# A change to a kernel

A Trainium2 kernel in raw Bass. Each change is traced through the code before it is run; then its result is given, and at the end why.

## The inputs

From the reference program:

~~~python
kernel_name = 'mk_gnn_preln_d4_gnn_r8_7ad552'
~~~

The reference program's inputs, by name, type and shape:

~~~text
x: float32 [12500, 48]
src: int32 [212500]
dst: int32 [212500]
edge_attr_40: float32 [212500, 40]
edge_weight: float32 [212500]
edge_weight1: float32 [212500, 1]
node_type_119: int32 [12500]
node_vec: float32 [12500]
L1_gnn_W1: float32 [48, 40]
L1_gnn_b1: float32 [48]
L1_gnn_W2: float32 [48, 48]
L1_gnn_b2: float32 [48]
L1_gnn_emb: float32 [119, 32]
L1_gnn_adaptW: float32 [32, 32]
L1_gnn_gamma: float32 [48]
L1_gnn_beta: float32 [48]
~~~

## The kernel

This version passes the check below. Parts that the changes do not touch are left out, as marked.

~~~python
import concourse.bass as bass
from concourse import mybir
from contextlib import ExitStack
N = 12500
C = 48
E = 212500
R = 40
NEL = 119
GE = 32
P = 128
NB_BITS = 7
NB = -(-N // P)
NPAD = NB * P
NBW = NB + 2
G = 4
RING = 4
GB = 2 * RING
U = G * GB
NG = -(-E // (P * U)) * GB
T = NG * G
TURNS = NG // GB
GS = 4
QS = NG // GS
GW = G * P
AHEAD = 3
DEPTH = GB
LEAD = DEPTH - 2
TI = T + LEAD * G
PARTS = 3
C0 = C + GE
CS = C + 1
CT = C + 2
K = 4
TRASH = NPAD
NR = NPAD + P
CLEARS = 24
CLEARED = NR // CLEARS
CLEARED_P = 66
CUTOFF = 6.0
LN_EPS = 1e-5
BIG = 2.0 ** 100
LAYERS = 2
ZB = 7
ZR = 3
PI = 3.141592653589793
def gnn_kernel(nc, x, dst_cols, src_cols, dst_rows, src_rows, w_cols, logit_cols, logit_rows,
# ... lines 47 to 51 left out
    ALU = mybir.AluOpType
    ACT = mybir.ActivationFunctionType
    X_AXIS = mybir.AxisListType.X
    ds = bass.ds
    with ExitStack() as ctx:
        def sb(name, shape, dt=f32):
            return ctx.enter_context(nc.sbuf_tensor(name, shape, dt))
        def sem(name):
            return ctx.enter_context(nc.semaphore(name))
        def dram(name, shape, dt=f32):
            return nc.dram_tensor(name, shape, dt, kind="Internal").ap()
# ... lines 63 to 94 left out
        idx = sb("idx", [P, DEPTH * G], i32)
# ... lines 96 to 118 left out
        def ps(name, shape):
            return ctx.enter_context(nc.psum_tensor(name, shape, f32))
        psum_acc = ctx.enter_context(nc.psum_tensor("psum_acc", [P, 2, 512], f32))
# ... lines 122 to 134 left out
        ring = tbl_flat[:, 0:DEPTH * G * CS].rearrange("p (s c) -> p s c", c=CS)
# ... lines 136 to 146 left out
        def by_partition(t, c):
            return t.rearrange("(p b) c -> p b c", p=P)[:, :, c[0]:c[1]]
        def layernorm_relu(link, nv, s_var, s_std, turn, src, dst, mul=None, room=None, made=None):
            squares = scratch[:, 0:NB * C].rearrange("p (b c) -> p b c", c=C) if room is None else room
            step = NB if room is None else NB // 2
# ... lines 152 to 159 left out
            nv.tensor_scalar(v, v, 1.0 / C, LN_EPS, ALU.mult, ALU.add).then_inc(s_var, 1)
            nv.wait_ge(s_std, turn + 1)
            link(nv.reciprocal(r, stat[:, 3, :]))
            if mul is None:
# ... lines 164 to 178 left out
        def centre(link, nv, s_centred, src, dst):
            s = stat[:, 0, :]
            for b in halves:
                link(nv.tensor_reduce(out=s[:, b], in_=src[:, b, :], axis=X_AXIS, op=ALU.add))
                link(nv.tensor_scalar(s[:, b], s[:, b], 1.0 / C, None, ALU.mult))
                nv.tensor_tensor(dst[:, b, :], src[:, b, :], spread(s, b), ALU.subtract).then_inc(s_centred, 1)
        def variance(link, nv, s_squared, s_var, turn, squares):
            v = stat[:, 1, :]
            for r, b in enumerate(halves):
                nv.wait_ge(s_squared, 2 * turn + r + 1)
                link(nv.tensor_reduce(out=v[:, b], in_=squares[:, b, :], axis=X_AXIS, op=ALU.add))
            nv.tensor_scalar(v, v, 1.0 / C, LN_EPS, ALU.mult, ALU.add).then_inc(s_var, 1)
        def square(act, s_centred, s_squared, turn, dst, squares):
            for r, b in enumerate(halves):
                act.wait_ge(s_centred, 2 * turn + r + 1)
                nc.scalar.activation(squares[:, b, :], dst[:, b, :], ACT.Square).then_inc(s_squared, 1)
        def split(link, to, x, left):
# ... lines 196 to 198 left out
            link(nv.tensor_tensor(to[:, :, 2, :], left, to[:, :, 1, :], ALU.subtract))
        def std(act, s_var, s_std, turn):
            act.wait_ge(s_var, turn + 1)
            nc.scalar.activation(stat[:, 3, :], stat[:, 1, :], ACT.Sqrt).then_inc(s_std, 1)
        def chain(eng, name):
# ... lines 204 to 227 left out
        ZT = NB // ZB
        with nc.Block() as block:
            @block.sync
            def _(sp):
                sp.dma_start(int_a, src_cols).then_inc(s_ints, 16)
                sp.dma_start(int_b, dst_cols).then_inc(s_ints, 16)
                sp.dma_start(dr_i, dst_rows.rearrange("(q j) e -> q (j e)", j=GS)).then_inc(s_rowints, 16)
                sp.dma_start(sr_i, src_rows.rearrange("(q j) e -> q (j e)", j=GS)).then_inc(s_rowints, 16)
                sp.dma_start(w[:, 0:T], w_cols).then_inc(s_w, 16)
                sp.dma_start(nodes[:, :, :].rearrange("p b c -> p (b c)"), x).then_inc(s_x, 16)
                sp.dma_start(lg[:, 0:T], logit_cols).then_inc(s_lg, 16)
                sp.wait_ge(s_srowd, 1)
                for k in range(2):
                    sp.dma_start(rows16_dram[k].rearrange("(q j) e -> q (j e)", j=GS), rows16[:, k, :]).then_inc(s_srowout, 16)
                sp.wait_ge(s_ranged, 1)
                sp.dma_start(ranges_dram, idx[0:QS, 0:2 * GS]).then_inc(s_rangeout, 16)
                sp.wait_ge(s_rangeout, 16)
                sp.dma_start(ranges[0:1, :], ranges_dram.rearrange("q j -> (q j)").unsqueeze(0)).then_inc(s_rangein, 16)
                sp.wait_ge(s_rangein, 16)
                sp.wait_ge(s_srowout, 32)
                sp.wait_ge(s_lg, 16)
            @block.gpsimd
            def _(pool):
                nc.gpsimd.iota(iota[:, :], pattern=[[1, NBW * P]], base=0, channel_multiplier=0).then_inc(s_consts, 1)
                nc.gpsimd.memset(lower[:, :], 1.0).then_inc(s_consts, 1)
                pool.wait_ge(s_consts, 2)
                nc.gpsimd.affine_select(out=lower[:, :], in_=lower[:, :], compare_op=ALU.is_gt, fill=0.0,
                                        base=0, pattern=[[-1, P]], channel_multiplier=1).then_inc(s_consts, 1)
            @block.scalar
            def _(act):
                act.dma_start(multc[:, :], mult).then_inc(s_small, 16)
                act.dma_start(gammab[:, :], gamma.partition_broadcast(P)).then_inc(s_small, 16)
                act.dma_start(betab[:, :], beta.partition_broadcast(P)).then_inc(s_small, 16)
                act.dma_start(w1s[:, :], w1_t).then_inc(s_small, 16)
                act.dma_start(b1s[:, :], b1).then_inc(s_small, 16)
                act.dma_start(w2s[:, :], w2e).then_inc(s_small, 16)
                act.dma_start(ea[:, 0:GE], emb).then_inc(s_small, 16)
                act.dma_start(embts[:, :], emb_t).then_inc(s_small, 16)
                act.dma_start(adapts[:, :], adapt_t).then_inc(s_small, 16)
                act.wait_ge(s_small, 9 * 16)
            @block.vector
            def _(dve):
                link = chain(dve, "s_setup_chain")
                nv.memset(zeros[:, :], 0.0)
                nv.memset(segmax[:, :], -BIG)
                for columns in (srow, dstf, w, lg):
                    nv.memset(columns[:, T:TI], 0.0)
                nv.memset(hid[:, :, :], 1.0)
                nv.memset(gate[:, :, :, :], 1.0)
                nv.memset(adaptg[:, :], 0.0)
                dve.wait_ge(s_ints, 32)
                nv.tensor_copy(dstf[:, 0:T], int_b)
                link(nv.tensor_scalar(int_c, int_a, NB_BITS, None, ALU.logical_shift_right))
                link(nv.tensor_scalar(int_a, int_a, P - 1, None, ALU.bitwise_and))
                link(nv.scalar_tensor_tensor(out=srow[:, 0:T], in0=int_a, scalar=float(NB), in1=int_c, op0=ALU.mult, op1=ALU.add))
                dve.wait_ge(s_rowints, 32)
                tmp = scratch[0:QS, 0:GS * GW].bitcast(i32)
                link(nv.tensor_scalar(tmp, sr_i, NB_BITS, None, ALU.logical_shift_right))
                link(nv.tensor_scalar(sr_i, sr_i, P - 1, None, ALU.bitwise_and))
                nv.tensor_copy(rows16[:, 0, :], dr_i)
                nv.scalar_tensor_tensor(out=rows16[:, 1, :], in0=sr_i, scalar=float(NB),
                                        in1=tmp, op0=ALU.mult, op1=ALU.add).then_inc(s_srowd, 1)
                d4 = dr_i.rearrange("q (j e) -> q j e", j=GS)
                lo = wk_i[0:QS, 0:GS]
                hi = wk_i[0:QS, GS:2 * GS]
                link(nv.tensor_reduce(out=lo, in_=d4, axis=X_AXIS, op=ALU.min))
                link(nv.tensor_reduce(out=hi, in_=d4, axis=X_AXIS, op=ALU.max))
                link(nv.tensor_scalar(lo, lo, NB_BITS, None, ALU.logical_shift_right))
                link(nv.tensor_scalar(hi, hi, NB_BITS, None, ALU.logical_shift_right))
                pairs = idx[0:QS, 0:2 * GS].rearrange("q (j k) -> q j k", k=2)
                link(nv.tensor_copy(pairs[:, :, 0], lo))
                link(nv.tensor_scalar(pairs[:, :, 1], hi, 1.0, None, ALU.add))
                nv.memset(stat[:, 3, 1:2], 0.0).then_inc(s_ranged, 1)
        with nc.Block() as block:
            @block.sync
            def _(sp):
                sp.wait_ge(s_zout, ZT)
                sp.dma_start(by_partition(table0, (C, C0)), embst).then_inc(s_embout, 16)
                for k in range(2):
                    sp.wait_ge(s_h0, k + 1)
                    sp.dma_start(by_partition(table0, (0, C))[:, k * NB // 2:(k + 1) * NB // 2, :],
                                 h[:, k * NB // 2:(k + 1) * NB // 2, :]).then_inc(s_table0, 16)
                sp.wait_ge(s_table0, 32)
                sp.wait_ge(s_embout, 16)
            @block.gpsimd
            def _(pool):
                nc.gpsimd.iota(int_a[:, 0:1], pattern=[[0, 1]], base=0, channel_multiplier=1).then_inc(s_consts, 1)
                nc.gpsimd.iota(int_a[:, 1:1 + NBW], pattern=[[P, NBW]], base=0, channel_multiplier=1).then_inc(s_consts, 1)
                nc.gpsimd.iota(int_a[:, 1 + NBW:2 + NBW], pattern=[[0, 1]], base=TRASH, channel_multiplier=1).then_inc(s_consts, 1)
                pool.wait_ge(s_typec, 1)
                for q in range(ZT):
                    pool.wait_ge(s_zin[q % ZR], 16 * (q // ZR + 1))
                    if q >= 2:
                        pool.wait_ge(s_zmm, q - 1)
                    nc.gpsimd.tensor_scalar(zhot[:, q % 2, :], zc[:, q % ZR, :], typec[0:NEL, 0:1], None,
                                            ALU.is_equal).then_inc(s_zhot, 1)
            @block.vector
            def _(dve):
                link = chain(dve, "s_const_chain")
                dve.wait_ge(s_consts, 6)
                nv.tensor_copy(typec[:, :], int_a[:, 0:1]).then_inc(s_typec, 1)
                dve.wait_ge(s_eamm, 1)
                link(nv.tensor_copy(node[:, :], int_a[:, 1:1 + NBW]))
                link(nv.tensor_copy(trash[:, :], int_a[:, 1 + NBW:2 + NBW]))
                link(nv.tensor_scalar(far[:, :], node[:, :], -BIG, None, ALU.mult))
                nv.tensor_copy(ea[:, GE:2 * GE], psum_mlp[0][0:NEL, 0:GE]).then_inc(s_ea, 1)
                room = tbl_flat[:, 0:NB // 2 * C].rearrange("p (b c) -> p b c", c=C)
                layernorm_relu(link, nv, s_var, s_std, 0, nodes[:, :, :], h[:, :, :], room=room, made=s_h0)
                a, b = int_a.bitcast(f32), int_b
                k12 = 2 * CUTOFF
                link(nv.tensor_scalar(a, w[:, 0:T], -1.0, None, ALU.mult))
                link(nv.tensor_tensor(a, a, w[:, 0:T], ALU.max))
                link(nv.tensor_scalar(b, a, 1.0 / k12, None, ALU.mult))
                link(nv.scalar_tensor_tensor(out=a, in0=b, scalar=-k12, in1=a, op0=ALU.mult, op1=ALU.add))
                c = cw[:, :]
                link(nv.tensor_scalar(c, a, -1.0, None, ALU.mult))
                link(nv.tensor_tensor(a, a, c, ALU.max))
                link(nv.tensor_scalar(c, a, -1.0, k12, ALU.mult, ALU.add))
                link(nv.tensor_tensor(a, a, c, ALU.min))
                nv.tensor_scalar(a, a, -PI / CUTOFF, PI / 2, ALU.mult, ALU.add).then_inc(s_sinin, 1)
                dve.wait_ge(s_sin, 1)
                link(nv.tensor_scalar(c, c, 0.5, 0.5, ALU.mult, ALU.add))
                link(nv.scalar_tensor_tensor(out=c, in0=w[:, 0:T], scalar=CUTOFF, in1=c, op0=ALU.is_lt, op1=ALU.mult))
                dve.wait_ge(s_zout, ZT)
                dve.wait_ge(s_embout, 16)
                link(nv.memset(embq[:, NB:NBW, :, :], 0.0))
                split(link, embq[:, 0:NB, :, :], embq32, scratch[:, 0:NB * GE].rearrange("p (b c) -> p b c", c=GE))
            @block.tensor
            def _(pe):
                nc.tensor.matmul(psum_mlp[0][0:NEL, 0:GE], embts[:, :], adapts[:, :], start=True, stop=True).then_inc(s_eamm, 1)
                pe.wait_ge(s_ea, 1)
                for q in range(ZT):
                    pe.wait_ge(s_zhot, q + 1)
                    if q >= 2:
                        pe.wait_ge(s_zout, q - 1)
                    for b in range(ZB):
                        last = nc.tensor.matmul(psum_exp[q % 2][:, b * 2 * GE:(b + 1) * 2 * GE],
                                                zhot[:, q % 2, b * P:(b + 1) * P], ea[:, :], start=True, stop=True)
                    last.then_inc(s_zmm, 1)
            @block.scalar
            def _(act):
                for q in range(min(ZR, ZT)):
                    act.dma_start(zc[:, q, :], type_row[0, q * ZB * P:(q + 1) * ZB * P].partition_broadcast(NEL)).then_inc(s_zin[q], 16)
                for q in range(ZT):
                    if q == ZT - 2:
                        act.wait_ge(s_sinin, 1)
                        nc.scalar.activation(cw[:, :], int_a.bitcast(f32), ACT.Sin).then_inc(s_sin, 1)
                    act.wait_ge(s_zmm, q + 1)
                    pv = psum_exp[q % 2][:, 0:ZB * 2 * GE].rearrange("p (b c) -> p b c", c=2 * GE)
                    nc.scalar.copy(embst[:, q * ZB:(q + 1) * ZB, :], pv[:, :, 0:GE])
                    nc.scalar.copy(embq32[:, q * ZB:(q + 1) * ZB, :], pv[:, :, GE:2 * GE]).then_inc(s_zout, 1)
                    if q == 5:
                        std(act, s_var, s_std, 0)
                    if q + ZR < ZT:
                        act.dma_start(zc[:, q % ZR, :], type_row[0, (q + ZR) * ZB * P:(q + ZR + 1) * ZB * P].partition_broadcast(NEL)).then_inc(s_zin[q % ZR], 16)
        s_rows = [sem(f"s_rows{j}") for j in range(RING)]
        s_prod32 = sem("s_prod32")
        s_part0 = sem("s_part0")
        s_rest = sem("s_rest")
        s_part1 = sem("s_part1")
        s_part2 = sem("s_part2")
        s_hot = sem("s_hot")
        s_mm = sem("s_mm")
        s_added = sem("s_added")
        s_onet = sem("s_onet")
        s_exp = sem("s_exp")
        s_pen = sem("s_pen")
        s_wmax = sem("s_wmax")
        s_maxed = sem("s_maxed")
        s_closed = sem("s_closed")
        s_seen = sem("s_seen")
        s_landed_rows = [sem(f"s_landed_rows{j}") for j in range(DEPTH)]
        s_spread = sem("s_spread")
        s_picked = sem("s_picked")
        s_kept = sem("s_kept")
        wn_dve = nc.vector.alloc_register("dve_window")
        wn_act = nc.scalar.alloc_register("act_window")
        wn_pe = nc.tensor.alloc_register("pe_window")
        before_dve = nc.vector.alloc_register("dve_block_before")
        room_dve = nc.vector.alloc_register("dve_room")
        range_regs = {e: [e.alloc_register(f"range{k}_{n}") for k in range(2 * GB)]
                      for n, e in (("dve", nc.vector), ("pe", nc.tensor), ("act", nc.scalar))}
        def load_ranges(eng, i):
            regs = range_regs[eng]
            eng.load(regs, ranges[0:1, ds(i * (2 * GB), 2 * GB)])
            return [(eng.snap(regs[2 * j], min_val=0, max_val=NB - 1), eng.snap(regs[2 * j + 1], min_val=1, max_val=NB))
                    for j in range(GB)]
        def first_pass(name, src_table, cols, weights):
            s_idx = sem(name + "_idx")
            s_free = sem(name + "_free")
            s_clear = sem(name + "_clear")
            s_zero = sem(name + "_zero")
            s_cleared = sem(name + "_cleared")
            s_bcast = [sem(f"{name}_bcast{r}") for r in range(2)]
            s_attr = [sem(f"{name}_attr{r}") for r in range(2)]
            s_mlp1 = sem(name + "_mlp1")
            s_hid = sem(name + "_hid")
            s_hidout = [sem(f"{name}_hidout{r}") for r in range(2)]
            width = src_table.shape[1]
            with nc.Block() as block:
                @block.gpsimd
                def _(pool):
                    def gather(g, j):
                        pool.wait_ge(s_idx, g + 1)
                        pool.sem_inc(s_seen, 1)
                        for u in range(j % RING * G, (j % RING + 1) * G):
                            pool.indirect_dma_start(
                                out=rows[:, u, 0:width], out_offset=None, in_=src_table,
                                in_offset=bass.IndirectOffsetOnAxis(ap=idx[:, u:u + 1], axis=0)).then_inc(s_rows[j % RING], 16)
                    with pool.Fori(0, TURNS) as i:
                        for j in range(GB):
                            gather(i * GB + j, j)
                    gather(NG, NG)
                @block.sync
                def _(sp):
                    for r in range(2):
                        sp.sem_inc(s_hidout[r], 16)
                    sp.wait_ge(s_zero, 1)
                    def store_hidden(g, par):
                        sp.wait_ge(s_hid, g + 3)
                        sp.sem_inc(s_seen, 1)
                        sp.dma_start(hid_dram[:, ds(g * GW, GW)], hid[0:C, par, :]).then_inc(s_hidout[par], 16)
                    def load_pair(i, peeled):
                        for j in range(2):
                            sp.wait_ge(s_mlp1, i * 2 + (j + 1))
                            sp.sem_inc(s_seen, 1)
                            sp.dma_start(attr[j % 2], attr_t[:, ds((i * 2 + j) * GW, GW)]).then_inc(s_attr[j % 2], 16)
                            sp.wait_ge(s_free, i * 2 + (j + RING - 1))
                            sp.sem_inc(s_seen, 1)
                            sp.dma_start(drow[:, j % 2, :], rows16_dram[0, ds(i * 2 + j, 1), :].squeeze(0).partition_broadcast(P)).then_inc(s_bcast[j % 2], 16)
                            sp.dma_start(lrow[:, j % 2, :], logit_rows[ds(i * 2 + j, 1), :].squeeze(0).partition_broadcast(P)).then_inc(s_bcast[j % 2], 16)
                            if j >= 2 or not peeled:
                                store_hidden(i * 2 + (j - 2), j % 2)
                    load_pair(0, True)
                    for c in range(K):
                        with sp.Fori(1 + c * CLEARS, 1 + (c + 1) * CLEARS) as i:
                            load_pair(i, False)
                            sp.dma_start(sums[c][ds((i - (1 + c * CLEARS)) * CLEARED, CLEARED), :].rearrange("(p r) c -> p (r c)", p=CLEARED_P),
                                         clear).then_inc(s_cleared, 16)
                    with sp.Fori(1 + K * CLEARS, NG // 2) as i:
                        load_pair(i, False)
                    for g in (NG - 2, NG - 1):
                        store_hidden(g, g % 2)
                    for r in range(2):
                        sp.wait_ge(s_hidout[r], 16 + 16 * NG // 2)
                    sp.wait_ge(s_cleared, K * CLEARS * 16)
                @block.scalar
                def _(act):
                    def stage(slot, column):
                        nc.scalar.copy(idx[:, slot * G:(slot + 1) * G], srow[:, ds(column, G)]).then_inc(s_idx, 1)
                    def part0(g, par):
                        act.wait_ge(s_prod32, g + 1)
                        act.sem_inc(s_seen, 1)
                        nc.scalar.copy(parts[:, par, :, 0, 0:cols], prod[:, par, :, 0:cols]).then_inc(s_part0, 1)
                    def part1(g, par):
                        act.wait_ge(s_rest, g + 1)
                        act.sem_inc(s_seen, 1)
                        nc.scalar.copy(parts[:, par, :, 1, 0:cols], rest[:, :, 0:cols]).then_inc(s_part1, 1)
                    def weigh(i, j):
                        act.wait_ge(s_rows[j % RING], i * (GB // RING * 16 * G) + (j // RING + 1) * 16 * G)
                        act.sem_inc(s_seen, 1)
                        for u in range(G):
                            last = nc.scalar.activation(prod[:, j % 2, u, 0:cols], rows[:, j % RING * G + u, 0:cols], ACT.Copy,
                                                        scale=weights[:, ds(i * U + (j * G + u), 1)])
                        last.then_inc(s_prod32, 1)
# ... lines 493 to 527 left out
                def _(dve):
# ... lines 529 to 536 left out
                    def leave(g, par):
                        dve.wait_ge(s_part0, g + 1)
                        nv.tensor_tensor(rest[:, :, 0:cols], prod[:, par, :, 0:cols], parts[:, par, :, 0, 0:cols], ALU.subtract).then_inc(s_rest, 1)
                    def part2(g, par):
                        dve.wait_ge(s_part1, g + 1)
                        nv.tensor_tensor(parts[:, par, :, 2, 0:cols], rest[:, :, 0:cols], parts[:, par, :, 1, 0:cols], ALU.subtract).then_inc(s_part2, 1)
                    leave(0, 0)
                    with dve.Fori(0, TURNS) as i:
                        spans = load_ranges(dve, i)
                        for j in range(GB):
# ... lines 547 to 549 left out
                            dve.sem_inc(s_seen, 1)
                            with dve.Fori(*spans[j]) as k:
                                win = dve.snap(wn_dve)
                                nv.tensor_tensor(onehot[:, :, :], iota[:, ds(k * P, P)].unsqueeze(1).to_broadcast([P, G, P]),
# ... lines 554 to 556 left out
                                dve.sem_inc(s_seen, 1)
                                nv.tensor_scalar(onet[:, :], drow[:, j % 2, :], node[:, ds(k, 1)], None, ALU.is_equal).then_inc(s_onet, 1)
                                dve.wait_ge(s_pen, win)
                                dve.wait_ge(s_maxed, win)
# ... lines 561 to 564 left out
                                dve.wait_ge(s_mm, win)
                                nv.tensor_tensor(acc[:, ds(k, 1), 0:cols].rearrange("p b c -> p (b c)"), acc[:, ds(k, 1), 0:cols].rearrange("p b c -> p (b c)"),
                                                 psum_acc[:, 0, 0:cols], ALU.add).then_inc(s_added, 1)
                                dve.wait_ge(s_wmax, win)
                                nv.tensor_tensor(segmax[:, ds(k, 1)], segmax[:, ds(k, 1)], wmax[:, :],
# ... lines 570 to 576 left out
                                                               scalar=0.0, op0=ALU.mult, op1=ALU.add,
                                                               accum_out=adaptg[:, u:u + 1])
                            last.then_inc(s_free, 1)
                @block.tensor
                def _(pe):
                    pe.sem_inc(s_mlp1, 2)
                    pe.reg_mov(wn_pe, 1)
                    with pe.Fori(0, TURNS) as i:
                        spans = load_ranges(pe, i)
                        for j in range(GB):
                            g = i * GB + j
                            pe.wait_ge(s_attr[j % 2], i * (8 * GB) + 16 * (j // 2 + 1))
                            pe.sem_inc(s_seen, 1)
                            pe.wait_ge(s_hid, g + 1)
                            pe.sem_inc(s_seen, 1)
                            nc.tensor.matmul(psum_mlp[j % 2][0:C, :], w1s[:, :], attr[j % 2], start=True, stop=True).then_inc(s_mlp1, 1)
                            pe.wait_ge(s_free, g + (RING - 1))
                            nc.tensor.matmul(psum_exp[j % 2][:, 0:G * GE], zeros[0:1, 0:P], zeros[0:1, 0:G * GE],
                                             start=True, stop=False)
                            pe.wait_ge(s_part2, g + 1)
                            pe.sem_inc(s_seen, 1)
                            with pe.Fori(*spans[j]) as k:
                                win = pe.snap(wn_pe)
                                pe.wait_ge(s_hot, win)
                                for u in range(G):
                                    for q in range(PARTS):
                                        last = nc.tensor.matmul(psum_acc[:, 0, 0:cols], onehot[:, u, :], parts[:, j % 2, u, q, 0:cols],
                                                                start=(u == 0 and q == 0), stop=(u == G - 1 and q == PARTS - 1))
                                last.then_inc(s_mm, 1)
                                pe.wait_ge(s_onet, win)
                                for u in range(G):
                                    for q in range(PARTS):
                                        last = nc.tensor.matmul(psum_exp[j % 2][:, u * GE:(u + 1) * GE], onet[:, u * P:(u + 1) * P],
                                                                embq[:, ds(k, 1), q, :].rearrange("p b c -> p (b c)"),
                                                                start=False, stop=False)
                                last.then_inc(s_exp, 1)
                                pe.reg_add(wn_pe, wn_pe, 1)
                            nc.tensor.matmul(psum_exp[j % 2][:, 0:G * GE], zeros[0:1, 0:P], zeros[0:1, 0:G * GE],
                                             start=False, stop=True).then_inc(s_closed, 1)
        def light_pass(order, name, src_table, cols, weights, total, before=None):
            s_idx = sem(name + "_idx")
            s_done = sem(name + "_done")
            s_clear = sem(name + "_clear")
            s_weighed = sem(name + "_weighed")
            s_flushed = sem(name + "_flushed")
            arrived = order * TURNS * 16 * G
            with nc.Block() as block:
                @block.gpsimd
                def _(pool):
                    with pool.Fori(0, TURNS) as i:
                        for j in range(GB):
                            pool.wait_ge(s_idx, i * GB + (j + 1))
                            pool.sem_inc(s_seen, 1)
                            for u in range(j * G, (j + 1) * G):
                                pool.indirect_dma_start(
                                    out=ring[:, u, 0:cols], out_offset=None, in_=src_table,
                                    in_offset=bass.IndirectOffsetOnAxis(ap=idx[:, u:u + 1], axis=0)).then_inc(s_landed_rows[j], 16)
                @block.scalar
                def _(act):
                    def stage(slot, column):
                        nc.scalar.copy(idx[:, slot * G:(slot + 1) * G], srow[:, ds(column, G)]).then_inc(s_idx, 1)
                    for j in range(LEAD):
                        stage(j, j * G)
                    with act.Fori(0, TURNS) as i:
                        for j in range(GB):
                            act.wait_ge(s_done, i * GB + (j + 1))
                            act.sem_inc(s_seen, 1)
                            stage((j + LEAD) % DEPTH, i * U + (j + LEAD) * G)
                            act.wait_ge(s_landed_rows[j], i * (16 * G) + (arrived + 16 * G))
                            act.sem_inc(s_seen, 1)
                            for u in range(G):
                                last = nc.scalar.activation(ring[:, j * G + u, 0:cols], ring[:, j * G + u, 0:cols], ACT.Copy,
                                                            scale=weights[:, ds(i * U + (j * G + u), 1)])
                            last.then_inc(s_weighed, 1)
                @block.vector
                def _(dve):
                    if before is not None:
                        before(dve)
                    nv.memset(acc_flat, 0.0).then_inc(s_clear, 1)
                    nv.memset(psum_acc[:, :, 0:CS], 0.0).then_inc(s_clear, 1)
                    dve.wait_ge(s_clear, 2)
                    dve.sem_inc(s_done, 1)
                    if order == 0:
                        dve.sem_inc(s_kept, 1)
                        dve.reg_mov(wn_dve, 1)
                    dve.reg_mov(before_dve, NB)
                    def keep(win, s_made):
                        k = dve.snap(before_dve, min_val=0, max_val=NB)
                        block_acc = total[:, ds(k, 1), 0:cols].rearrange("p b c -> p (b c)")
                        dve.wait_ge(s_kept, win)
                        dve.wait_ge(s_picked, win + 1)
                        nv.tensor_tensor(block_acc, block_acc,
                                         psum_acc[:, ds((win + 1) & 1, 1), 0:cols].rearrange("p r c -> p (r c)"), ALU.add).then_inc(s_made, 1)
                    with dve.Fori(0, TURNS) as i:
                        spans = load_ranges(dve, i)
                        for j in range(GB):
                            dve.reg_mov(room_dve, dve.snap(wn_dve))
                            with dve.Fori(*spans[j]) as k:
                                win = dve.snap(wn_dve)
                                dve.wait_ge(s_picked, dve.snap(room_dve))
                                dve.sem_inc(s_seen, 1)
                                nv.tensor_tensor(hot[:, j % 2, :, :],
                                                 iota[:, ds(k * P, P)].unsqueeze(1).to_broadcast([P, G, P]),
                                                 dstf[:, ds(i * U + j * G, G)].unsqueeze(2).to_broadcast([P, G, P]),
                                                 ALU.is_equal).then_inc(s_spread, 1)
                                keep(win, s_kept)
                                dve.reg_mov(before_dve, k)
                                dve.reg_add(wn_dve, wn_dve, 1)
                                dve.reg_add(room_dve, wn_dve, 1)
                            dve.sem_inc(s_done, 1)
                    keep(dve.snap(wn_dve), s_flushed)
                @block.tensor
                def _(pe):
                    if order == 0:
                        pe.sem_inc(s_picked, 2)
                        pe.reg_mov(wn_pe, 1)
                    with pe.Fori(0, TURNS) as i:
                        spans = load_ranges(pe, i)
                        for j in range(GB):
                            pe.wait_ge(s_weighed, i * GB + (j + 1))
                            pe.sem_inc(s_seen, 1)
                            with pe.Fori(*spans[j]) as k:
                                win = pe.snap(wn_pe)
                                pe.wait_ge(s_kept, win)
                                pe.sem_inc(s_seen, 1)
                                pe.wait_ge(s_spread, win)
                                for u in range(G):
                                    last = nc.tensor.matmul(psum_acc[:, ds(win & 1, 1), 0:cols].rearrange("p r c -> p (r c)"),
                                                            hot[:, j % 2, u, :], ring[:, j * G + u, 0:cols],
                                                            start=(u == 0), stop=(u == G - 1))
                                last.then_inc(s_picked, 1)
                                pe.reg_add(wn_pe, wn_pe, 1)
# ... lines 709 to 715 left out
            def _(dve):
                link = chain(dve, "s_epi0_chain")
                for b in halves:
                    link(nv.tensor_tensor(nodes[:, b, :], nodes[:, b, :], acc[:, b, 0:C], ALU.add))
                centre(link, nv, s_centred1, nodes[:, :, :], h[:, :, :])
                variance(link, nv, s_squared1, s_var1, 0, hm)
                link(nv.memset(table[:, NB:NBW, :, :], 0.0))
                link(nv.tensor_tensor(adapt[:, G:], adapt[:, G:], cw[:, :], ALU.mult))
                dve.wait_ge(s_std1, 1)
                link(nv.reciprocal(rstd[:, :], stat[:, 3, :]))
                link(nv.tensor_tensor(stat[:, 2, :], rstd[:, :], multc[:, :], ALU.mult))
                for b in halves:
                    nv.scalar_tensor_tensor(out=hm[:, b, :], in0=h[:, b, :], scalar=0.0, in1=spread(stat[:, 2, :], b),
                                            op0=ALU.max, op1=ALU.mult).then_inc(s_hm, 1)
                for r, b in enumerate(halves):
                    dve.wait_ge(s_high, r + 1)
                    nv.tensor_tensor(left1[:, b, :], hm[:, b, :], table[:, b, 0, 0:C], ALU.subtract).then_inc(s_left, 1)
                small = stat[:, 0, :].unsqueeze(2)
                split(link, table[:, 0:NB, :, C:C + 1], multc[:, :].unsqueeze(2), small)
                split(link, table[:, 0:NB, :, C + 1:CT], segmax[:, 0:NB].unsqueeze(2), small)
                for r, b in enumerate(halves):
                    dve.wait_ge(s_middle, r + 1)
                    link(nv.tensor_tensor(table[:, b, 2, 0:C], left1[:, b, :], table[:, b, 1, 0:C], ALU.subtract))
            @block.scalar
            def _(act):
                square(act, s_centred1, s_squared1, 0, h[:, :, :], hm)
                std(act, s_var1, s_std1, 0)
                for r, b in enumerate(halves):
                    act.wait_ge(s_hm, r + 1)
                    nc.scalar.copy(table[:, b, 0, 0:C], hm[:, b, :]).then_inc(s_high, 1)
                for r, b in enumerate(halves):
                    act.wait_ge(s_left, r + 1)
                    nc.scalar.copy(table[:, b, 1, 0:C], left1[:, b, :]).then_inc(s_middle, 1)
# ... lines 749 to 764 left out
        with nc.Block() as block:
            @block.sync
            def _(sp):
                with sp.Fori(0, TURNS) as i:
                    for j in range(GB):
                        g = i * GB + j
                        sp.wait_ge(s_mlp, g + 1)
                        sp.sem_inc(s_seen, 1)
                        sp.dma_start(hid[0:C, j % 2, :], hid_dram[:, ds(g * GW, GW)]).then_inc(s_hidin[j % 2], 16)
                        sp.wait_ge(s_msg, g + 1)
                        sp.sem_inc(s_seen, 1)
                        sp.dma_start(drow[:, j % 2, :], rows16_dram[0, ds(g, 1), :].squeeze(0).partition_broadcast(P)).then_inc(s_in[j % 2], 16)
                        sp.dma_start(srcrow[:, j % 2, :], rows16_dram[1, ds(g, 1), :].squeeze(0).partition_broadcast(P)).then_inc(s_in[j % 2], 16)
                sp.wait_ge(s_mlp, NG + 1)
                sp.sem_inc(s_hidin[NG % 2], 16)
            @block.vector
            def _(dve):
                dve.sem_inc(s_msg, 2)
                dve.sem_inc(s_exp1, 1)
                dve.reg_mov(wn1_dve, 1)
                def leave(g, par):
                    dve.wait_ge(s_p0, g + 1)
                    nv.tensor_tensor(rest[:, :, :], prod[:, par, :, :], parts[:, par, :, 0, :], ALU.subtract).then_inc(s_r, 1)
                def part2(g, par):
                    dve.wait_ge(s_p1, g + 1)
                    nv.tensor_tensor(parts[:, par, :, 2, :], rest[:, :, :], parts[:, par, :, 1, :], ALU.subtract).then_inc(s_p2, 1)
                def turn(i, peeled):
                    spans = load_ranges(dve, i)
                    for j in range(GB):
                        g = i * GB + j
                        behind = j > 0 or not peeled
                        dve.wait_ge(s_in[j % 2], i * (16 * GB) + 32 * (j // 2 + 1))
                        dve.sem_inc(s_seen, 1)
                        with dve.Fori(*spans[j]) as k:
                            win = dve.snap(wn1_dve)
                            dve.wait_ge(s_exp1, win)
                            dve.sem_inc(s_seen, 1)
                            nv.tensor_scalar(onet[:, :], drow[:, j % 2, :], node[:, ds(k, 1)], None, ALU.is_equal).then_inc(s_onet1, 1)
                            dve.reg_add(wn1_dve, wn1_dve, 1)
                        if j >= 2 or not peeled:
                            dve.wait_ge(s_comb, g - 1)
                            dve.sem_inc(s_seen, 1)
                        for u in range(G):
                            nv.tensor_scalar(same[:, j % 2, u, :], srcrow[:, j % 2, u * P:(u + 1) * P],
                                             srow[:, ds(i * U + (j * G + u), 1)], None, ALU.is_equal).then_inc(s_same, 1)
                        if behind:
                            leave(g - 1, (j - 1) % 2)
                        dve.wait_ge(s_same, g * G + G)
                        dve.sem_inc(s_seen, 1)
                        for u in range(G):
                            nv.tensor_tensor_reduce(out=onehot[:, u, 0:P], in0=same[:, j % 2, u, :], in1=lower[:, :], scale=1.0, scalar=0.0,
                                                    op0=ALU.mult, op1=ALU.max, accum_out=dup[:, u:u + 1]).then_inc(s_dup, 1)
                        if behind:
                            part2(g - 1, (j - 1) % 2)
                        dve.wait_ge(s_dup, g * G + G)
                        nv.scalar_tensor_tensor(out=dmp[:, :], in0=srow[:, ds(i * U + j * G, G)], scalar=trash[:, 0:1],
                                                in1=dup[:, :], op0=ALU.subtract, op1=ALU.mult).then_inc(s_dmp, 1)
                        dve.wait_ge(s_closed1, g + 1)
                        dve.sem_inc(s_seen, 1)
                        ph = psum_exp[j % 2][:, 0:G * CT].rearrange("p (g c) -> p g c", c=CT)
                        nv.tensor_tensor(lg[:, ds(i * U + j * G, G)], lg[:, ds(i * U + j * G, G)], ph[:, :, C + 1], ALU.subtract)
                        dve.wait_ge(s_gate, g + 3)
                        nv.tensor_tensor(prod[:, j % 2, :, :], gate[:, j % 2, :, :], ph[:, :, 0:CS], ALU.mult).then_inc(s_msg, 1)
                        dve.wait_ge(s_dmp, g + 1)
                        dve.wait_ge(s_landed, g + (RING - 1))
                        nv.tensor_tensor(idx[:, j % RING * G:(j % RING + 1) * G], srow[:, ds(i * U + j * G, G)], dmp[:, :],
                                         ALU.subtract).then_inc(s_idx1, 1)
                turn(0, True)
                with dve.Fori(1, TURNS) as i:
                    turn(i, False)
                leave(NG - 1, (NG - 1) % 2)
                part2(NG - 1, (NG - 1) % 2)
            @block.tensor
            def _(pe):
# ... lines 839 to 849 left out
                def combine(g, par):
# ... lines 851 to 857 left out
                    last.then_inc(s_comb, 1)
                def turn(i, peeled):
                    spans = load_ranges(pe, i)
                    for j in range(GB):
                        g = i * GB + j
                        pe.wait_ge(s_msg, g + 1)
                        nc.tensor.matmul(psum_exp[j % 2][:, 0:G * CT], zeros[0:1, 0:P], zeros[0:1, 0:G * CT], start=True, stop=False)
                        with pe.Fori(*spans[j]) as k:
                            win = pe.snap(wn1_pe)
                            pe.wait_ge(s_onet1, win)
                            for u in range(G):
                                for q in range(PARTS):
                                    last = nc.tensor.matmul(psum_exp[j % 2][:, u * CT:(u + 1) * CT], onet[:, u * P:(u + 1) * P],
                                                            table[:, ds(k, 1), q, :].rearrange("p b c -> p (b c)"),
                                                            start=False, stop=False)
                            last.then_inc(s_exp1, 1)
                            pe.reg_add(wn1_pe, wn1_pe, 1)
                        nc.tensor.matmul(psum_exp[j % 2][:, 0:G * CT], zeros[0:1, 0:P], zeros[0:1, 0:G * CT], start=False,
                                         stop=True).then_inc(s_closed1, 1)
                        second_layer(i, j + 1)
                        if j > 0 or not peeled:
                            combine(g - 1, (j - 1) % 2)
# ... lines 880 to 885 left out
            def _(act):
                act.sem_inc(s_out, 2)
                act.sem_inc(s_gate, 2)
                def part0(g, par):
                    act.wait_ge(s_msg, g + 3)
                    act.sem_inc(s_seen, 1)
                    nc.scalar.copy(parts[:, par, :, 0, :], prod[:, par, :, :]).then_inc(s_p0, 1)
                def part1(g, par):
                    act.wait_ge(s_r, g + 1)
                    act.sem_inc(s_seen, 1)
                    nc.scalar.copy(parts[:, par, :, 1, :], rest[:, :, :]).then_inc(s_p1, 1)
                def hand_over(g, slot):
                    act.wait_ge(s_comb, g + 1)
                    act.sem_inc(s_seen, 1)
                    act.wait_ge(s_landed, g + (RING - 1))
                    nc.scalar.activation(rows[:, slot * G:(slot + 1) * G, 0:CS],
                                         psum_comb[slot % 2][:, 0:G * CS].rearrange("p (g c) -> p g c", c=CS), ACT.Copy).then_inc(s_out, 1)
                def turn(i, peeled):
                    for j in range(GB):
                        g = i * GB + j
                        act.wait_ge(s_mlp, g + 3)
                        act.sem_inc(s_seen, 1)
                        act.wait_ge(s_msg, g + 1)
                        act.sem_inc(s_seen, 1)
                        for u in range(G):
                            t = i * U + (j * G + u)
                            last = nc.scalar.activation(gate[:, j % 2, u, 0:C], psum_mlp[j % 2][:, u * C:(u + 1) * C], ACT.Identity,
                                                        scale=cw[:, ds(t, 1)], bias=adapt[:, ds(t + G, 1)])
                        last.then_inc(s_gate, 1)
                        if j > 0 or not peeled:
                            part1(g - 1, (j - 1) % 2)
                        part0(g, j % 2)
                        if j > 0 or not peeled:
                            hand_over(g - 1, (j - 1) % RING)
                turn(0, True)
                with act.Fori(1, TURNS) as i:
                    turn(i, False)
                part1(NG - 1, (NG - 1) % 2)
                hand_over(NG - 1, RING - 1)
            @block.gpsimd
            def _(pool):
                pool.sem_inc(s_landed, RING)
                def turn(i, peeled):
                    for j in range(GB):
                        g = i * GB + j
                        pool.wait_ge(s_idx1, g + 1)
                        pool.sem_inc(s_seen, 1)
                        pool.wait_ge(s_out, g + 3)
                        pool.sem_inc(s_seen, 1)
                        for u in range(j * G, (j + 1) * G):
                            c, slot = u % K, u % (RING * G)
                            if u >= K or not peeled:
                                pool.wait_ge(s_scat[c], i * (16 * U // K) + 16 * (u // K))
                                pool.sem_inc(s_seen, 1)
                            pool.indirect_dma_start(out=sums[c], out_offset=bass.IndirectOffsetOnAxis(ap=idx[:, slot:slot + 1], axis=0),
                                                    in_=rows[:, slot, 0:CS], in_offset=None, compute_op=ALU.add).then_inc(s_scat[c], 16)
                        pool.sem_inc(s_landed, 1)
                turn(0, True)
                with pool.Fori(1, TURNS) as i:
                    turn(i, False)
                for c in range(K):
                    pool.wait_ge(s_scat[c], 16 * T // K)
        s_var2 = sem("s_var2"); s_std2 = sem("s_std2"); s_centred2 = sem("s_centred2"); s_squared2 = sem("s_squared2")
        s_exped = sem("s_exped")
# ... lines 950 to 963 left out
            def _(sp):
                for r in range(2):
                    for c in range(K):
                        if c == 3 and r == 1:
                            sp.wait_ge(s_used, 1)
                        sp.dma_start(copy_room(c, r), sums[c][0:NPAD, :].rearrange("(p b) c -> p (b c)", p=P)[:, r * half49:(r + 1) * half49]).then_inc(s_sum[r][c], 16)
                table_out(sp, s_t2, s_t2out, table2, tbl_flat[:, 0:n49])
            @block.vector
            def _(dve):
                link = chain(dve, "s_epi1_chain")
                for b in halves:
                    link(nv.scalar_tensor_tensor(out=h[:, b, :], in0=h[:, b, :], scalar=0.0, in1=spread(rstd, b), op0=ALU.max, op1=ALU.mult))
                link(nv.tensor_tensor(nodes[:, :, :], nodes[:, :, :], betab[:, :].unsqueeze(1).to_broadcast([P, NB, C]), ALU.add))
                for r, b in enumerate(halves):
                    part = flat_acc[:, r * half49:(r + 1) * half49]
                    dve.wait_ge(s_sum[r][0], 16)
                    for c in range(1, K):
                        dve.wait_ge(s_sum[r][c], 16)
                        nv.tensor_tensor(part, part, copy_room(c, r), ALU.add).then_inc(s_used, 1)
                        dve.wait_ge(s_used, r * (K - 1) + c)
                    tot = stat[:, 0, b]
                    link(nv.tensor_scalar(tot, acc[:, b, C], 1e-8, None, ALU.max))
                    link(nv.reciprocal(stat[:, 1, b], tot))
                    link(nv.tensor_tensor(agg[:, b, :], agg[:, b, :], spread(stat[:, 1, :], b), ALU.mult))
                    link(nv.tensor_tensor(h[:, b, :], h[:, b, :], agg[:, b, :], ALU.add))
                centre(link, nv, s_centred2, h[:, :, :], agg)
                variance(link, nv, s_squared2, s_var2, 0, sq2)
                link(nv.memset(t2[:, :, C:CS], 1.0))
                dve.wait_ge(s_std2, 1)
                link(nv.reciprocal(stat[:, 2, :], stat[:, 3, :]))
                for b in halves:
                    link(nv.tensor_tensor(agg[:, b, :], agg[:, b, :], spread(stat[:, 2, :], b), ALU.mult))
                    link(nv.tensor_tensor(agg[:, b, :], agg[:, b, :], gammab[:, :].unsqueeze(1).to_broadcast([P, NB // 2, C]), ALU.mult))
                    link(nv.tensor_tensor(nodes[:, b, :], nodes[:, b, :], agg[:, b, :], ALU.add))
                centre(link, nv, s_centred2, nodes[:, :, :], t2[:, :, 0:C])
                variance(link, nv, s_squared2, s_var2, 1, sq2)
                dve.wait_ge(s_std2, 2)
                link(nv.reciprocal(stat[:, 2, :], stat[:, 3, :]))
                for b in halves:
                    nv.scalar_tensor_tensor(out=t2[:, b, 0:C], in0=t2[:, b, 0:C], scalar=0.0, in1=spread(stat[:, 2, :], b),
                                            op0=ALU.max, op1=ALU.mult).then_inc(s_t2, 1)
            @block.scalar
            def _(act):
                nc.scalar.activation(lg[:, :], lg[:, :], ACT.Exp).then_inc(s_exped, 1)
                square(act, s_centred2, s_squared2, 0, agg, sq2)
                std(act, s_var2, s_std2, 0)
                square(act, s_centred2, s_squared2, 1, t2[:, :, 0:C], sq2)
                std(act, s_var2, s_std2, 1)
                act.wait_ge(s_exped, 1)
# ... lines 1013 to 1016 left out
        with nc.Block() as block:
            @block.sync
            def _(sp):
                table_out(sp, s_h3, s_h3out, table3[0], h_flat)
            @block.vector
            def _(dve):
                link = chain(dve, "s_epi2_chain")
                a3 = acc[:, 0:NB, 0:C]
                link(nv.tensor_scalar(stat[:, 0, :], acc[:, 0:NB, C], 1e-30, None, ALU.max))
                link(nv.reciprocal(stat[:, 1, :], stat[:, 0, :]))
                for b in halves:
                    link(nv.tensor_tensor(a3[:, b, :], a3[:, b, :], spread(stat[:, 1, :], b), ALU.mult))
                    nv.tensor_scalar(e3[:, b, :], a3[:, b, :], 0.0, None, ALU.min).then_inc(s_neg, 1)
                for b in halves:
                    link(nv.scalar_tensor_tensor(out=nodes[:, b, :], in0=a3[:, b, :], scalar=0.0, in1=nodes[:, b, :], op0=ALU.max, op1=ALU.add))
                for r, b in enumerate(halves):
                    dve.wait_ge(s_elu, r + 1)
                    link(nv.scalar_tensor_tensor(out=nodes[:, b, :], in0=e3[:, b, :], scalar=-1.0, in1=nodes[:, b, :], op0=ALU.add, op1=ALU.add))
                centre(link, nv, s_centred3, nodes[:, :, :], h[:, :, :])
                variance(link, nv, s_squared3, s_var3, 0, e3)
                dve.wait_ge(s_std3, 1)
                link(nv.reciprocal(stat[:, 2, :], stat[:, 3, :]))
                for b in halves:
                    nv.scalar_tensor_tensor(out=h[:, b, :], in0=h[:, b, :], scalar=0.0, in1=spread(stat[:, 2, :], b),
                                            op0=ALU.max, op1=ALU.mult).then_inc(s_h3, 1)
            @block.scalar
            def _(act):
                for r, b in enumerate(halves):
                    act.wait_ge(s_neg, r + 1)
                    nc.scalar.activation(e3[:, b, :], e3[:, b, :], ACT.Exp).then_inc(s_elu, 1)
                square(act, s_centred3, s_squared3, 0, h[:, :, :], e3)
                std(act, s_var3, s_std3, 0)
# ... lines 1049 to 1054 left out
            def _(sp):
                sp.dma_start(table3[1].rearrange("(p b) c -> p (b c)", p=P), acc_flat[:, 0:NB * C]).then_inc(s_y1out, 16)
                sp.wait_ge(s_y1out, 16)
# ... lines 1058 to 1065 left out
            def _(dve):
                for b in halves:
                    nv.scalar_tensor_tensor(out=nodes[:, b, :], in0=y1[:, b, :], scalar=third, in1=nodes[:, b, :],
                                            op0=ALU.mult, op1=ALU.add).then_inc(s_res, 1)
            @block.sync
            def _(sp):
                for r in range(2):
                    sp.wait_ge(s_res, r + 1)
                    sp.dma_start(out[:, r * NB // 2 * C:(r + 1) * NB // 2 * C], nodes[:, halves[r], :].rearrange("p b c -> p (b c)")).then_inc(s_resout, 16)
                sp.wait_ge(s_resout, 32)
def kernel(x, src, dst, edge_attr_40, edge_weight, edge_weight1, node_type_119, node_vec, L1_gnn_W1, L1_gnn_b1,
# ... lines 1077 to 1106 left out
    args = [nc.dram_tensor(k, v.shape, mybir.dt.from_np(v.dtype), kind="ExternalInput").ap() for k, v in arrays.items()]
    out = nc.dram_tensor("out", (P, NB * C), mybir.dt.float32, kind="ExternalOutput").ap()
# ... lines 1109 to 1113 left out
~~~

## The check

Each version is built for the chip and then run in the instruction-level simulator with its race detector on. The run must end, and the outputs must be finite and agree with the reference within bounds. A version can fail by a data race, a semaphore race, a deadlock, NaN or inf, wrong values, a read of memory that it has not written, or a refusal by the build. The simulator fills memory that was never written with NaN and refuses most reads of bytes that still belong to an earlier tile.

## Change 1, to the kernel above

~~~diff
--- before.py
+++ after.py
@@ -396,7 +396,7 @@
         s_maxed = sem("s_maxed")
         s_closed = sem("s_closed")
         s_seen = sem("s_seen")
-        s_landed_rows = [sem(f"s_landed_rows{j}") for j in range(DEPTH)]
+        s_landed_rows = [sem(f"s_landed_rows{u}") for u in range(G)]
         s_spread = sem("s_spread")
         s_picked = sem("s_picked")
         s_kept = sem("s_kept")
@@ -619,18 +619,28 @@
             s_clear = sem(name + "_clear")
             s_weighed = sem(name + "_weighed")
             s_flushed = sem(name + "_flushed")
-            arrived = order * TURNS * 16 * G
+            arrived = order * TURNS * 16 * GB
             with nc.Block() as block:
                 @block.gpsimd
                 def _(pool):
-                    with pool.Fori(0, TURNS) as i:
+                    def turn(i, peeled):
                         for j in range(GB):
                             pool.wait_ge(s_idx, i * GB + (j + 1))
                             pool.sem_inc(s_seen, 1)
-                            for u in range(j * G, (j + 1) * G):
+                            for u in range(G):
+                                if j > 0 or not peeled:
+                                    pool.wait_ge(s_landed_rows[u], i * (16 * GB) + (arrived + 16 * j))
+                                    pool.sem_inc(s_seen, 1)
                                 pool.indirect_dma_start(
-                                    out=ring[:, u, 0:cols], out_offset=None, in_=src_table,
-                                    in_offset=bass.IndirectOffsetOnAxis(ap=idx[:, u:u + 1], axis=0)).then_inc(s_landed_rows[j], 16)
+                                    out=ring[:, j * G + u, 0:cols], out_offset=None, in_=src_table,
+                                    in_offset=bass.IndirectOffsetOnAxis(ap=idx[:, j * G + u:j * G + u + 1], axis=0)).then_inc(s_landed_rows[u], 16)
+                    if order == 0:
+                        turn(0, True)
+                        with pool.Fori(1, TURNS) as i:
+                            turn(i, False)
+                    else:
+                        with pool.Fori(0, TURNS) as i:
+                            turn(i, False)
                 @block.scalar
                 def _(act):
                     def stage(slot, column):
@@ -642,9 +652,9 @@
                             act.wait_ge(s_done, i * GB + (j + 1))
                             act.sem_inc(s_seen, 1)
                             stage((j + LEAD) % DEPTH, i * U + (j + LEAD) * G)
-                            act.wait_ge(s_landed_rows[j], i * (16 * G) + (arrived + 16 * G))
-                            act.sem_inc(s_seen, 1)
                             for u in range(G):
+                                act.wait_ge(s_landed_rows[u], i * (16 * GB) + (arrived + 16 * (j + 1)))
+                                act.sem_inc(s_seen, 1)
                                 last = nc.scalar.activation(ring[:, j * G + u, 0:cols], ring[:, j * G + u, 0:cols], ACT.Copy,
                                                             scale=weights[:, ds(i * U + (j * G + u), 1)])
                             last.then_inc(s_weighed, 1)
~~~

### Trace

1. The diff by hunk.
 - Hunk 1: `s_landed_rows` shrinks from DEPTH = 8 semaphores, one per ring slot group, to G = 4, one per lane `u`.
 - Hunk 2: `arrived` becomes `order * TURNS * 16 * GB`. The pool body becomes `turn(i, peeled)`, with a wait on `s_landed_rows[u]` before each gather. The gather writes `ring[:, j * G + u, 0:cols]`, reads `idx[:, j * G + u:j * G + u + 1]` and increments lane semaphore `u`. For order 0, turn 0 is peeled; later orders loop from 0.
 - Hunk 3: the scalar engine's single wait per group becomes one wait per lane, inside `for u in range(G)`, before each in-place activation.

2. Constants. N = 12500 gives NB = 98. E = 212500 and P * U = 128 * 32 = 4096 give 52 turns, so NG = 52 * 8 = 416 and T = 1664. DEPTH = GB = 8 and LEAD = 6. One lane now receives one gather per group, 16 each, so 8 * 16 = 128 per turn and 416 * 16 = 6656 per pass. `arrived` is order * 52 * 16 * 8 = order * 6656, which matches.

3. Do the new slices name the same bytes? The old loop ran `u` over `range(j * G, (j + 1) * G)` and used `ring[:, u]` and `idx[:, u:u + 1]`. The new one runs `u` over 0..3 with `j * G + u`. For j = 0 that is slots 0 to 3, for j = 7 slots 28 to 31, inside the 32 of `idx` [P, DEPTH * G] and of `ring`. The slots are identical. The shape of the offset operand stays [P, 1], and the gather stays on the pool queue, which the Trainium skill gives as the engine for indirect DMA.

4. Pool waits, order 0. Turn 0 has `i` as the Python integer 0. For j = 0 the wait is skipped, so no value 0 is waited for. For j = 1 lane 0 waits for 0 + 0 + 16, the one gather already issued on it. For j = 7 it waits for 112, after seven gathers. In `pool.Fori(1, TURNS)`, i = 1, j = 0 waits for 128, with eight gathers issued. At i = 25, j = 3 it waits for 3248, and 203 gathers came before it: 203 * 16 = 3248. At i = 51, j = 7 it waits for 6528 + 112 = 6640, with 415 gathers before. Each target is exactly the sum already issued on that lane, never more.

5. Pool waits, order 1. `pool.Fori(0, TURNS)` at i = 0, j = 0 waits for 6656 + 0, the total left by order 0. Is that total complete? The scalar engine of order 0 waits at its last group for 51 * 128 + 16 * 8 = 6656 on every lane. Order 2 starts at 13312, again the sum of the two passes. The wait passes at once in both.

6. Scalar waits. At g = 8i + j the target is 128 i + arrived + 16 (j + 1) = arrived + 16 (g + 1). For g = 0 it is 16, for g = 203 it is 3264, for g = 415 it is 6656. That is the gather for this group and every earlier one on that lane.

7. Can a different gather supply the increments of that wait? The Trainium skill's DMA page warns that two DMAs in flight on one semaphore may fill the count before the first has landed, and asks for one semaphore per in-flight slot. Here several groups share a lane semaphore, so this is the serious question. Suppose group 1 lane 0 were in flight with group 0 lane 0: partial counts of both might make 16. But the pool executes `pool.wait_ge(s_landed_rows[u], ...16 * j)` for lane 0 before issuing group 1, so group 0 has its full 16 first. The count in the range 16g+1..16(g+1) then belongs to group g alone. At most one gather per lane is in flight, and the four in flight use four semaphores.

8. The pool may run ahead of the scalar engine, so the lane may already read 16 (g + 2) when target 16 (g + 1) is tested. The wait is a greater-or-equal one, and nothing in the light pass clears the semaphore. A larger value still implies group g landed, by the order in step 7. The wait at the pool also orders the later increments after the earlier ones.

9. Ring reuse. The gather for g + 8 overwrites the slots of g. It needs `s_idx` at g + 9. Six groups are staged before the loop, and scalar iteration h stages h + 6, so group g + 8 is staged at h = g + 2, after `act.wait_ge(s_done, g + 3)`. `s_done` starts with one increment, so g + 3 means that the vector loop closed group g + 1, whose waits on `s_picked` and `s_kept` are unchanged. The reuse gate for the matmul's reads still stands, for slot 0 at g = 0 as for any later one. Was the scalar activation on g finished? `s_weighed` precedes those matmuls, and that increment still sits on `last`, the lane 3 activation. The skill describes the scalar queue as strict FIFO. Lanes 0 to 2 precede it there.

10. Reuse of `idx`. Stage h writes slot (h + 6) % 8, the slot of group h - 2. Its offsets are read by gathers of group h - 2. The removed group wait stood after `stage`; the new lane waits stand there too. At iteration h - 2 the scalar engine waited for all four lanes at 16 (h - 1), so all readers had landed before iteration h. For h = 2, stage 8 overwrites slot 0 after all lanes reached 16 at iteration 0. Moving the waits into the lane loop drops none of them before that point.

11. Each activation on `ring[:, j * G + u]` reads bytes written by lane u only. Its own lane wait precedes it, so lane 0 may start while lane 3 is in flight, into different slots. The tensor engine reads only after `s_weighed`, hence after lane 3's wait and activation.

12. Could a cycle arise? The pool's new wait depends only on gathers already issued, which wait on no engine. Scalar iteration g needs gather g, which needs `s_idx` g + 1; for g = 6 that is stage 6, made in iteration 0. Iteration 0 needs `s_done` 1, given at the start. No new edge runs back from the scalar engine to the pool beyond `s_idx`, so the chain advances.

13. Values. Three passes (`table2`, `table3[0]`, `table3[1]`) would bring a lane to 19968. `s_seen` also grows, by 1660 or 1664 on the pool and 1248 on the scalar engine per pass, and no printed line waits on it. A small doubt about the upper limit of a semaphore remains. Semaphore use falls by four.

14. Other users of `s_landed_rows[j]`: no printed line outside `light_pass` uses it. Parts are left out and cannot be judged.

15. Weighing. The riskiest new access is the scalar read of `ring[:, j * G + u]` under a semaphore shared by successive groups. It is closed by the pool's wait for 16 * j plus the turn base before each further gather on the lane. The bases, the peeled start and both reuse chains agree in numbers. More serialised gathers cost time, with no fault found. The forecast is a pass.

Verdict before the run: it passes the check (chance of passing: 90 in 100).

### Result

The version passed the check. It also gave the right result on a Trainium2 chip.

## Why change 1 passed

A near version failed with a semaphore race:

~~~text
SemaphoreRace: Pool (I-6612) waits for semaphore $149 s_landed_rows0 >= 16, which can be met by Pool (I-6585) (incremented it to 16) and also by Pool (I-6606) (incremented it to 64): on hardware the wait may pass after either.
~~~

From that version to this one (the hunks that bear on the fault; one other is left out):

~~~diff
--- before.py
+++ after.py
@@ -397,5 +397,5 @@
         s_closed = sem("s_closed")
         s_seen = sem("s_seen")
-        s_landed_rows = [sem(f"s_landed_rows{j}") for j in range(DEPTH)]
+        s_landed_rows = [sem(f"s_landed_rows{u}") for u in range(G)]
         s_spread = sem("s_spread")
         s_picked = sem("s_picked")
@@ -620,20 +620,26 @@
             s_weighed = sem(name + "_weighed")
             s_flushed = sem(name + "_flushed")
-            arrived = order * TURNS * 16 * G
+            arrived = order * TURNS * 16 * GB
             with nc.Block() as block:
                 @block.gpsimd
                 def _(pool):
-                    if order == 0:
-                        pool.sem_inc(s_landed_rows[GB - 1], 16 * G)
-                    with pool.Fori(0, TURNS) as i:
+                    def turn(i, peeled):
                         for j in range(GB):
                             pool.wait_ge(s_idx, i * GB + (j + 1))
                             pool.sem_inc(s_seen, 1)
                             for u in range(G):
-                                pool.wait_ge(s_landed_rows[(j - 1) % GB], i * (16 * G) + (arrived + 16 * (u + 1)))
-                                pool.sem_inc(s_seen, 1)
+                                if j > 0 or not peeled:
+                                    pool.wait_ge(s_landed_rows[u], i * (16 * GB) + (arrived + 16 * j))
+                                    pool.sem_inc(s_seen, 1)
                                 pool.indirect_dma_start(
                                     out=ring[:, j * G + u, 0:cols], out_offset=None, in_=src_table,
-                                    in_offset=bass.IndirectOffsetOnAxis(ap=idx[:, j * G + u:j * G + u + 1], axis=0)).then_inc(s_landed_rows[j], 16)
+                                    in_offset=bass.IndirectOffsetOnAxis(ap=idx[:, j * G + u:j * G + u + 1], axis=0)).then_inc(s_landed_rows[u], 16)
+                    if order == 0:
+                        turn(0, True)
+                        with pool.Fori(1, TURNS) as i:
+                            turn(i, False)
+                    else:
+                        with pool.Fori(0, TURNS) as i:
+                            turn(i, False)
                 @block.scalar
                 def _(act):
~~~

Four gathers can be in flight together, and the pool throttles them through partial progress. That is safe only if each increment that a wait does not count is ordered after that wait or after the increments that it counts. Here `s_landed_rows[u]` belongs to one lane, and `pool.wait_ge(s_landed_rows[u], i * (16 * GB) + (arrived + 16 * j))` stands before each further gather on it, except for the very first. Before group 1 lane 0 the target is 16, and only group 0 lane 0 has been issued on that semaphore. Before group 203 it is 3248 = 203 * 16.

The near version put all four gathers of a group on `s_landed_rows[j]` and then waited for `16 * (u + 1)`. At j = 1, u = 0 it waited for 16 while four unordered gathers could raise `s_landed_rows0` to 64. The message reports exactly this: the wait I-6612 for >= 16 can be met by I-6585 or by I-6606, likely the first and fourth gathers of group 0. The rule comes from the message and from the Trainium skill's DMA page: engines finish independently, so in-flight DMAs sharing a semaphore can fill each other's count. No chip result of the near version is shown.

The trace in hindsight. The forecast was right. Step 7 decided it: at most one gather is in flight per lane, so increments 16g+1 to 16(g+1) belong to group g. Steps 4 to 6 supply the exact totals: 3248 before group 203, and 6656 after all 416 groups. Step 13's "Three passes" rests on left-out calls and is a guess; its doubt about the semaphore limit is settled for this run by the simulator and chip passes. Step 14 depends on left-out lines for other users of `s_landed_rows`; the passes show no resulting fault.

To carry over. When throttling concurrent gathers, check that each increment that a partial wait does not count is ordered after that wait or after the increments that it counts: for example, a semaphore per lane, with a wait for its whole running total before the next gather on that lane.
